# A change to a kernel

A Trainium2 kernel in raw Bass. Each change is traced through the code before it is run; then its result is given, and at the end why.

## The inputs

The reference program's inputs, by name, type and shape:

~~~text
x: float32 [32, 64, 256]
ctx_2048: float32 [32, 64, 256]
mask_BxS2_ik0: int32 [32, 64]
L0_xattn_q_w: float32 [256, 256]
L0_xattn_q_b: float32 [256]
L0_xattn_kv_w: float32 [256, 512]
L0_xattn_kv_b: float32 [512]
L0_xattn_out_w: float32 [256, 256]
L0_xattn_out_b: float32 [256]
L0_xattn_postnorm_w: float32 [256]
L0_xattn_mlp_w1: float32 [256, 1024]
L0_xattn_mlp_b1: float32 [1024]
L0_xattn_mlp_w2: float32 [1024, 256]
L0_xattn_mlp_b2: float32 [256]
L1_xattn_ln1_w: float32 [256]
L1_xattn_ln1_b: float32 [256]
L1_xattn_ln2_w: float32 [256]
L1_xattn_ln2_b: float32 [256]
L1_xattn_maa_x: float32 [256]
L1_xattn_maa_w: float32 [256]
L1_xattn_maa_k: float32 [256]
L1_xattn_maa_v: float32 [256]
L1_xattn_maa_r: float32 [256]
L1_xattn_maa_g: float32 [256]
L1_xattn_maa_w1: float32 [256, 160]
L1_xattn_maa_w2: float32 [5, 32, 256]
L1_xattn_time_decay: float32 [256]
L1_xattn_decay_w1: float32 [256, 64]
L1_xattn_decay_w2: float32 [64, 256]
L1_xattn_faaaa: float32 [32, 8, 1]
L1_xattn_Wr: float32 [256, 256]
L1_xattn_Wk: float32 [256, 256]
L1_xattn_Wv: float32 [256, 256]
L1_xattn_Wg: float32 [256, 256]
L1_xattn_Wo: float32 [256, 256]
L1_xattn_gn_w: float32 [256]
L1_xattn_gn_b: float32 [256]
L1_xattn_fmaa_k: float32 [256]
L1_xattn_fmaa_r: float32 [256]
L1_xattn_fWk: float32 [256, 256]
L1_xattn_fWr: float32 [256, 256]
L1_xattn_fWv: float32 [256, 256]
~~~

## The kernel

This version passes the check below. Parts that the changes do not touch are left out, as marked.

~~~python
from contextlib import ExitStack
import numpy as np
import concourse.bass as bass
from concourse import mybir
B, L, C = 32, 64, 256
KEYS = 2 * L
NH0, DH = 16, 16
NH1, S = 32, 8
F = 4 * C
MAA = 5
DM, DD = 32, 64
P = 128
H = C // P
GB = 4
T = GB * L
TT = T // P
GROUPS = B // GB
R = 4
NS = (GB // 2) * R
FC = F // P
EPS0, EPS1 = 1e-6, 1e-5
MASKED = -1e30
BANK_USES = [
    ["q", "v1", "s1", "s3", "s5", "s7", "out", "m2"],
    ["k0", "s0", "s2", "s4", "s6", "norm", "m3"],
    ["k1", "p0", "p2", "p4", "p5", "p7", "m0", "mlp"],
    ["v0", "p1", "p3", "o0", "p6", "o1", "m1"],
    ["xa", "mix1", "mix4", "decay2", "g", "vr0", "vr3", "vr6", "rstd"],
    ["maa", "mix2", "decay1", "v", "vc", "vr1", "vr4", "vr7", "wo"],
    ["mix0", "mix3", "k", "r", "bonus", "vr2", "vr5", "var"],
    ["y", "xc", "fk", "fr", "fv"],
]
BANK_OF = {use: (b, k, len(uses)) for b, uses in enumerate(BANK_USES) for k, use in enumerate(uses)}
SETUP = 7
def build(nc, io):
    f32, f32r = mybir.dt.float32, mybir.dt.float32r
    bf16, i32 = mybir.dt.bfloat16, mybir.dt.int32
    ALU, ACT, AX = mybir.AluOpType, mybir.ActivationFunctionType, mybir.AxisListType
    mult, add, sub, amax = ALU.mult, ALU.add, ALU.subtract, ALU.max
# ... lines 40 to 45 stand in the diff
        w1 = sb("w1", [P, H, F])
        w2 = sb("w2", [P, FC, C])
        maa_w1 = sb("maa_w1", [P, H, MAA * DM])
        maa_w2 = sb("maa_w2", [P, C])
        maa_w2g = sb("maa_w2g", [DM, C])
        decay_w1 = sb("decay_w1", [P, H, DD])
        decay_w2 = sb("decay_w2", [DD, C])
        wr, wk, wv, wg, wo, fwk, fwr, fwv = (
            sb(n, [P, H, C]) for n in ("wr", "wk", "wv", "wg", "wo", "fwk", "fwr", "fwv"))
        cols = sb("cols", [P, 19, H])
        (QB, KB, POST, LN1W, LN1B, LN2W, LN2B, MAAX, MAA0, TD, U, GNW, GNB, FMK, FMR) = (
            0, 1, 2, 3, 4, 5, 6, 7, 8, 13, 14, 15, 16, 17, 18)
        b1 = sb("b1", [P, FC])
        rows = sb("rows", [P, 3, C])
        VB, OB, B2 = 0, 1, 2
# ... lines 61 to 69 left out
        power = sb("power", [P, TT])
        ones = sb("ones", [P, P], bf16)
        mask_i = sb("mask_i", [P, GB, L], i32)
        mask = sb("mask", [P, GB, KEYS], bf16)
        s0 = sb("s0", [P, GROUPS, S, H * GB])
        edge = sb("edge", [P, GROUPS, 2, H * GB])
# ... lines 76 to 82 stand in the diff
        nmax = sb("nmax", [P, NS, 4])
        den = sb("den", [P, NS, 4])
        rden = sb("rden", [P, NS, 4])
        prob = sb("prob", [P, 4, 4, KEYS])
        prob_T = sb("prob_T", [P, GB // 2, R, 4, P])
        att_T = sb("att_T", [P, H, T])
        nrm, res = (prob[:, i, :, :].rearrange("p j (a c) -> p (j a) c", a=1).rearrange(
# ... lines 90 to 104 stand in the diff
        th, thg = sb("th", [P, T]), sb("thg", [DM, T])
        mixed = sb("mixed", [P, MAA, H, T])
        d1 = sb("d1", [DD, T])
        w_sh = sb("w_sh", [P, H, GB, L])
        k1, r1 = sb("k1", [P, H, GB, L]), sb("r1", [P, H, GB, L])
        v_hi, v_lo = sb("v_hi", [P, H * T], f32r), sb("v_lo", [P, H * T], f32r)
        gate = sb("gate", [P, H, T])
        ew = gate[:, :, :].rearrange("p h (b l) -> p h b l", l=L)
# ... lines 113 to 116 left out
        rs = sb("rs", [P, NR, H * T])
        yc = sb("yc", [P, H, T])
        sq = ruk
# ... lines 120 to 125 stand in the diff
        bank_full = [sem(f"bank_full{b}") for b in range(8)]
        bank_free = [sem(f"bank_free{b}") for b in range(8)]
        def psum(use):
            return bank[BANK_OF[use][0]]
        def first(g):
            return isinstance(g, int) and g == 0
        def full(eng, use, g):
            b, k, n = BANK_OF[use]
            eng.wait_ge(bank_full[b], g * n + (k + 1))
        def room(eng, use, g):
            b, k, n = BANK_OF[use]
            if not first(g) or k:
                eng.wait_ge(bank_free[b], g * n + k)
        def taken(eng, use, g):
            b, k, n = BANK_OF[use]
            eng.wait_ge(bank_free[b], g * n + (k + 1))
        def filled(ins, use):
            ins.then_inc(bank_full[BANK_OF[use][0]], 1)
        def freed(ins, use):
            ins.then_inc(bank_free[BANK_OF[use][0]], 1)
        l0_w, l1_w, small_w = sem("l0_w"), sem("l1_w"), sem("small_w")
        mask_in, mask_done = sem("mask_in"), sem("mask_done")
        h_in, x_in, out_done = sem("h_in"), sem("x_in"), sem("out_done")
        setup = sem("setup")
        nmax_done = sem("nmax_done")
        rden_done = sem("rden_done")
# ... lines 152 to 160 stand in the diff
        sq_done, newton_done, gwide_done, z2_done, z_done = sem("sq_done"), sem("newton_done"), sem("gwide_done"), sem("z2_done"), sem("z_done")
        vhi_done, l1_const = sem("vhi_done"), sem("l1_const")
        xkr_done, kk_done, o_done = sem("xkr_done"), sem("kk_done"), sem("o_done")
        def seqs(ap):
            return ap.rearrange("p (a l) -> p a l", l=L)
        blk = ctx.enter_context(nc.Block())
        L0_LOADS = [(q_w, "q_w"), (k_w, "k_w"), (v_w, "v_w")]
        L0_LATER = [(ident, "ident"), (out_w, "out_w"), (w1, "w1"), (w2, "w2")]
        SMALL = [(b1, "b1"), (rows, "rows"), (cols, "cols"), (parity, "parity")]
        L1_LOADS = [(maa_w1, "maa_w1"), (maa_w2, "maa_w2"), (maa_w2g, "maa_w2g"), (decay_w1, "decay_w1"),
                    (decay_w2, "decay_w2"), (wr, "wr"), (wk, "wk"), (wv, "wv"), (wg, "wg"), (wo, "wo"),
                    (fwk, "fwk"), (fwr, "fwr"), (fwv, "fwv"), (block, "block"), (mean16, "mean16"), (fold, "fold"),
                    (kv[:, 0:2, :, :].rearrange("p s a l -> p (s a l)"), "rep"),
                    (kv[:, 2, 0:2, :].rearrange("p a l -> p (a l)"), "centre"), (s0, "s0"), (edge, "edge")]
        @blk.sync
# ... lines 176 to 182 stand in the diff
                if not first(g):
                    sp.wait_ge(mask_done, g)
                sp.dma_start(mask_i[:, :, :], io["mask"][:, bass.ds(g * GB, GB), :].broadcast_to([P, GB, L])).then_inc(mask_in, 16)
            def load_x(g):
                if not first(g):
                    taken(sp, "out", g - 1)
                sp.dma_start(x_tok[:, :, :], io["x"][bass.ds(g * T, T), :].rearrange(
                    "(t p) c -> p t c", p=P)).then_inc(x_in, 16)
            def store(g):
                sp.wait_ge(o_done, g + 1)
                sp.dma_start(io["out"][bass.ds(g * T, T), :].rearrange("(t p) c -> p t c", p=P),
                             o[:, :, :]).then_inc(out_done, 16)
            for dst, name in L0_LOADS:
                sp.dma_start(dst[:, :, :], io[name]).then_inc(l0_w, 16)
# ... lines 197 to 199 left out
            for dst, name in L0_LATER:
                sp.dma_start(dst[:], io[name]).then_inc(l0_w, 16)
# ... lines 202 to 204 left out
            with sp.Fori(2, GROUPS) as i:
# ... lines 206 to 209 left out
            for g in range(GROUPS - 2, GROUPS):
                store(g)
            sp.wait_ge(out_done, 16 * GROUPS)
        @blk.tensor
        def _(pe):
            mm = nc.tensor.matmul
            def project_T(use, w, x, g):
                room(pe, use, g)
                for m in range(H):
                    for k in range(H):
# ... lines 220 to 234 stand in the diff
                    for h in range(H):
                        last = nc.tensor.transpose(psum(use)[:, h * T + t * P:h * T + (t + 1) * P],
                                                   x[:, t, h * P:(h + 1) * P], ident[:, :])
                filled(last, use)
            def q_proj(g):
                pe.wait_ge(h_in, g * 16 + 16)
                room(pe, "q", g)
                for m in range(H):
                    for k in range(H):
# ... lines 244 to 264 stand in the diff
                    taken(pe, "q", g)
                    taken(pe, "k0", g)
                    taken(pe, "k1", g)
                    pe.wait_ge(mask_done, g + 1)
                room(pe, f"s{n}", g)
                out = psum(f"s{n}")
                for j in range(4):
                    b, h = 2 * bp + j // 2, j % 2
                    mm(out[:, j * P:(j + 1) * P], q_T[32 * r:32 * r + 32, h, b, :, :],
                       k_T[32 * r:32 * r + 32, h, b, :], start=j == 0, stop=False, skip_group_check=True)
                filled(mm(out[:, :], ones[32 * r:32 * r + 1, :], mask[32 * r:32 * r + 1, 2 * bp:2 * bp + 2, :]
                          .unsqueeze(2).broadcast_to([1, 2, H, KEYS]), start=False, stop=True,
                          skip_group_check=True), f"s{n}")
            def turn_probs(n, g):
                pe.wait_ge(prob_done, g * NS + n + 1)
                room(pe, f"p{n}", g)
# ... lines 281 to 298 left out
            def out_proj(g):
                taken(pe, "o1", g)
                project_tok("out", att_T, out_w, g)
            def turn_norm(g):
                pe.wait_ge(nrm_done, g + 1)
                turn("norm", nrm, g)
            def mlp_up(n, g):
                if n == 0:
                    taken(pe, "norm", g)
                room(pe, f"m{n}", g)
                for j in range(2):
                    c = (2 * n + j) * P
                    for k in range(H):
                        last = mm(psum(f"m{n}")[:, j * T:(j + 1) * T], w1[:, k, c:c + P], n_T[:, k, :],
                                  start=k == 0, stop=k == H - 1)
# ... lines 314 to 324 stand in the diff
                room(pe, "maa", g)
                for k in range(H):
                    mm(psum("maa")[:, 0:T], maa_w1[:, k, 0:P], xx[:, k, :], start=k == 0, stop=k == H - 1)
                for k in range(H):
                    last = mm(psum("maa")[0:DM, T:2 * T], maa_w1[:, k, P:P + DM], xx[:, k, :],
                              start=k == 0, stop=k == H - 1)
                filled(last, "maa")
            def mix(f, g):
                if f == 0:
                    taken(pe, "maa", g)
                room(pe, f"mix{f}", g)
# ... lines 336 to 379 left out
            def variance(g):
# ... lines 381 to 383 left out
                for t in range(TT):
                    for h in range(H):
                        c = (t * H + h) * n
                        last = mm(psum("var")[:, c:c + n], sq[:, h, t * P:(t + 1) * P], mean16[:, :],
                                  start=True, stop=True)
                filled(last, "var")
            def turn_rstd(g):
                pe.wait_ge(gwide_done, g + 1)
                room(pe, "rstd", g)
                for t in range(TT):
                    for h in range(H):
                        last = nc.tensor.transpose(psum("rstd")[:, h * T + t * P:h * T + (t + 1) * P],
                                                   g_wide[:, t, h * P:(h + 1) * P], ident[:, :])
                filled(last, "rstd")
            def w_out(g):
# ... lines 399 to 405 stand in the diff
                project_T("fk", fwk, xk2, g)
            def ffn_value(g):
                pe.wait_ge(kk_done, g + 1)
# ... lines 409 to 427 stand in the diff
                    if a and n == R + 3: attend(0, g0)
                if b: bonus_sum(g1); v_rep(0, g1); v_rep(1, g1)
                if a: attend(1, g0)
                if b: v_rep(2, g1)
                if a: out_proj(g0)
                for t in range(S):
# ... lines 434 to 446 stand in the diff
            pe.wait_ge(l1_w, 16 * len(L1_LOADS))
            pe.wait_ge(l1_const, 2)
            both(1, 0, None)
            with pe.Fori(2, GROUPS) as i:
                both(i, i - 1, i - 2)
            both(None, GROUPS - 1, GROUPS - 2)
            both(None, None, GROUPS - 1)
        @blk.scalar
        def _(act):
            fn = nc.scalar.activation
            def q_out(g):
                full(act, "q", g)
                for h in range(H):
                    for par in range(2):
# ... lines 461 to 471 stand in the diff
                    last = fn(prob[:, n % 4, j, :], psum(f"s{n}")[:, j * P:(j + 1) * P], ACT.Exp,
# ... lines 473 to 478 stand in the diff
            def squares(g):
                taken(act, "out", g)
                for t in range(TT):
                    last = fn(nrm[:, t, :], res[:, t, :], ACT.Square, accum_out=ss[:, t:t + 1])
                last.then_inc(ss_done, 1)
            def norm_T(g):
                full(act, "norm", g)
                for h in range(H):
                    last = fn(n_T[:, h, :], psum("norm")[:, h * T:(h + 1) * T], ACT.Identity,
                              scale=cols[:, POST, h:h + 1])
                freed(last, "norm")
            def gelu(n, g):
                full(act, f"m{n}", g)
                for j in range(2):
                    c = 2 * n + j
                    last = fn(hid[:, c, :], psum(f"m{n}")[:, j * T:(j + 1) * T], ACT.Gelu_apprx_tanh,
                              bias=b1[:, c:c + 1])
# ... lines 496 to 503 left out
            def decays(g):
                full(act, "decay2", g)
                for h in range(H):
                    last = fn(ew[:, h, :, :], seqs(psum("decay2")[:, h * T:(h + 1) * T]), ACT.Exp,
                              bias=cols[:, TD, h:h + 1])
                freed(last, "decay2")
                taken(act, "decay2", g)
                fn(w_sh[:, :, :, 1:L].rearrange("p h b l -> p (h b) l"),
                   ew[:, :, :, 0:L - 1].rearrange("p h b l -> p (h b) l"), ACT.Exp, scale=-1.0).then_inc(w_done, 1)
# ... lines 513 to 515 left out
            def v_high(g):
                full(act, "v", g)
                fn(v_hi[:, :], psum("v")[:, :], ACT.Copy).then_inc(vhi_done, 1)
            def gate_tanh(g):
                full(act, "g", g)
                act.wait_ge(w_done, g + 1)
                fn(gate[:, :, :], psum("g")[:, :], ACT.Tanh, scale=0.5).then_inc(tg_done, 1)
            def y_square(g):
                taken(act, "y", g)
                fn(sq[:, :, :], yc[:, :, :], ACT.Square).then_inc(sq_done, 1)
            def relu_square(g):
                full(act, "fk", g)
                freed(fn(kk[:, :, :], psum("fk")[:, :], ACT.Relu), "fk")
                taken(act, "fk", g)
                fn(kk[:, :, :], kk[:, :, :], ACT.Square).then_inc(kk_done, 1)
            def recept_tanh(g):
                full(act, "fr", g)
# ... lines 533 to 543 stand in the diff
                    if b and n == 7: keep("r", r1[:, :, :, :], g1)
                    if b and n == 8: gate_tanh(g1); keep("vc", v_c[:, :], g1)
                    if a and n >= 3 and n % 2: probs_T(n - 3, g0)
                if a: squares(g0); norm_T(g0)
                if a:
                    for n in range(FC // 2): gelu(n, g0)
                if b: y_square(g1)
            for dst, name in SMALL:
                act.dma_start(dst[:], io[name]).then_inc(small_w, 16)
            for dst, name in L1_LOADS:
                act.dma_start(dst[:], io[name]).then_inc(l1_w, 16)
            act.wait_ge(small_w, 16 * len(SMALL))
            act.wait_ge(setup, SETUP)
            both(0, None, None)
            both(1, 0, None)
            with act.Fori(2, GROUPS) as i:
                both(i, i - 1, i - 2)
            both(None, GROUPS - 1, GROUPS - 2)
            both(None, None, GROUPS - 1)
# ... lines 563 to 574 stand in the diff
            def normalise(n, g):
                pool.wait_ge(rden_done, g * NS + n + 1)
                p = prob[:, n % 4, :, :]
                tt(p, p, rden[:, n, :].unsqueeze(2).broadcast_to([P, 4, KEYS]), mult).then_inc(prob_done, 1)
            def rms_power(g):
# ... lines 580 to 587 stand in the diff
                nc.gpsimd.tensor_copy(kv[:, :, :, 0], s0[:, bass.ds(g, 1), :, :].rearrange(
                    "p g s a -> p (g s) a")).then_inc(s0_done, 1)
            def add_xa(f, g):
                taken(pool, f"mix{f}", g)
                m = mixed[:, f, :, :].rearrange("p h (b l) -> p (h b) l", l=L)
                tt(m, m, xa[:, :, :, 1:L + 1].rearrange("p h b l -> p (h b) l"), add).then_inc(mixed_done, 1)
            def read_state(t, g):
                if t == 0:
                    taken(pool, "r", g)
# ... lines 597 to 606 stand in the diff
                if b: read_state(0, g1); read_state(1, g1); read_state(2, g1)
# ... lines 608 to 624 stand in the diff
            def v_out(g):
                for n in range(2):
                    full(dve, f"v{n}", g)
                    for j in range(2):
                        last = tt(v_z[:, 2 * n + j, :, 0:4:3, :],
                                  psum(f"v{n}")[:, j * C:(j + 1) * C].rearrange("p (r a d) -> p r a d", a=2, d=DH),
                                  rows[:, VB, :].rearrange("p (r a d) -> p r a d", a=2, d=DH), add)
                    freed(last, f"v{n}")
            def mask_row(g):
                dve.wait_ge(mask_in, g * 16 + 16)
                full(dve, "v1", g)
                ts(mask[:, :, 0:L], mask_i[:, :, :], 0, MASKED, ALU.is_equal, mult).then_inc(mask_done, 1)
            def row_max(n, g):
                full(dve, f"s{n}", g)
                nc.vector.tensor_reduce(nmax[:, n, :], psum(f"s{n}")[:, :].rearrange("p (j k) -> p j k", j=4),
                                        AX.X, amax, negate=True).then_inc(nmax_done, 1)
            def reciprocals(n, g):
                taken(dve, f"s{n}", g)
                nc.vector.reciprocal(rden[:, n, :], den[:, n, :]).then_inc(rden_done, 1)
            def probs_T(n, g):
                full(dve, f"p{n}", g)
                freed(nc.vector.tensor_copy(prob_T[:, n // R, n % R, :, :],
                                            psum(f"p{n}")[:, :].rearrange("p (j q) -> p j q", j=4)), f"p{n}")
            def att_out(bp, g):
                full(dve, f"o{bp}", g)
                freed(nc.vector.tensor_copy(att_T[:, :, bp * P:(bp + 1) * P],
                                            psum(f"o{bp}")[:, 0:H * P].rearrange("p (h q) -> p h q", h=H)), f"o{bp}")
            def residual(use, dst, x, x_done, g):
# ... lines 653 to 659 stand in the diff
            def rms_norm(g):
                dve.wait_ge(rms_done, g + 1)
                taken(dve, "out", g)
                for t in range(TT):
                    last = ts(nrm[:, t, :], res[:, t, :], rms[:, t:t + 1], None, mult)
                last.then_inc(nrm_done, 1)
            def ln_stats(i, x, x_use, g):
# ... lines 667 to 700 stand in the diff
                for h in range(H):
                    last = lerp(xx, xa, sx, MAAX, h)
                last.then_inc(xx_done, 1)
            def mix_m(f, g):
                full(dve, f"mix{f}", g)
                for h in range(H):
                    last = stt(mixed[:, f, h, :], psum(f"mix{f}")[:, h * T:(h + 1) * T], cols[:, MAA0 + f, h:h + 1],
                               sx[:, h, :, :].rearrange("p b l -> p (b l)"), add, mult)
                freed(last, f"mix{f}")
            def v_low(g):
                dve.wait_ge(vhi_done, g + 1)
                freed(tt(v_lo[:, :], psum("v")[:, :], v_hi[:, :].bitcast(f32), sub), "v")
            def gate_out(g):
                dve.wait_ge(tg_done, g + 1)
                freed(stt(gate[:, :, :].rearrange("p h t -> p (h t)"), gate[:, :, :].rearrange("p h t -> p (h t)"),
# ... lines 716 to 722 left out
            def bonus_out(g):
                taken(dve, "vc", g)
                full(dve, "bonus", g)
                freed(tt(bonus[:, :], psum("bonus")[:, :], v_c[:, :], mult), "bonus")
            def scan(t, g):
                full(dve, f"vr{t}", g)
                if t == 0:
                    dve.wait_ge(w_done, g + 1)
                    dve.wait_ge(s0_done, g + 1)
                freed(tt(kv[:, t, :, 1:L], k1[:, :, :, 0:L - 1].rearrange("p h b l -> p (h b) l"),
                         psum(f"vr{t}")[:, :].rearrange("p (a l) -> p a l", l=L)[:, :, 0:L - 1], mult), f"vr{t}")
                if not first(g) or t >= NR:
                    dve.wait_ge(rs_done, g * S + (t - NR + 1 if t >= NR else 0))
                taken(dve, f"vr{t}", g)
                nc.vector.tensor_tensor_scan(state[:, t % NR, :], w_sh[:, :, :, :].rearrange("p h b l -> p (h b l)"),
                                             kv[:, t, :, :].rearrange("p a l -> p (a l)"), 0.0, mult,
                                             add).then_inc(state_done, 1)
# ... lines 740 to 746 left out
            def widen(g):
                taken(dve, "var", g)
                ts(g_rstd[:, :].bitcast(i32), gv[:, :].bitcast(i32), -0.5, float(0x5f3759df), mult,
                   add).then_inc(newton_done, 1)
                for n in range(3):
                    k = g * 10 + 3 * n
                    dve.wait_ge(newton_done, k + 1)
                    tt(g_t[:, :], g_rstd[:, :], g_rstd[:, :], mult).then_inc(newton_done, 1)
# ... lines 755 to 757 left out
                    stt(g_rstd[:, :], g_t[:, :], 1.5, g_rstd[:, :], add, mult).then_inc(newton_done, 1)
                dve.wait_ge(newton_done, g * 10 + 10)
                nc.vector.tensor_copy(g_wide[:, :, :].rearrange("p t (n s) -> p (t n) s", s=S),
                                      g_rstd[:, :].unsqueeze(2).broadcast_to([P, TT * NH1, S])
                                      ).then_inc(gwide_done, 1)
            def group_norm(g):
                full(dve, "rstd", g)
                freed(tt(z[:, :, :].rearrange("p h t -> p (h t)"), psum("rstd")[:, :],
                         yc[:, :, :].rearrange("p h t -> p (h t)"), mult), "rstd")
                taken(dve, "rstd", g)
                for h in range(H):
                    last = ts(z[:, h, :], z[:, h, :], gn_half[:, 0, h:h + 1], gn_half[:, 1, h:h + 1], mult, add)
                last.then_inc(z2_done, 1)
                dve.wait_ge(z2_done, g + 1)
                taken(dve, "g", g)
                tt(z[:, :, :], z[:, :, :], gate[:, :, :], mult).then_inc(z_done, 1)
# ... lines 774 to 780 stand in the diff
                taken(dve, "fr", g)
                freed(stt(tr[:, :, :].rearrange("p t c -> p (t c)"), tr[:, :, :].rearrange("p t c -> p (t c)"), 1.0,
                          psum("fv")[:, :], add, mult), "fv")
                if not first(g):
# ... lines 785 to 813 stand in the diff
                if a: rms_norm(g0)
                if b:
                    for t in range(5, S): scan(t, g1)
# ... lines 817 to 832 stand in the diff
            nc.vector.memset(ones[:, :], 1.0).then_inc(setup, 1)
            nc.vector.memset(power[:, :], -0.5).then_inc(setup, 1)
            dve.wait_ge(small_w, 16 * len(SMALL))
            ts(gn_half[:, :, :], cols[:, GNW:GNB + 1, :], 0.5, None, mult).then_inc(setup, 1)
            for par in range(2):
# ... lines 838 to 853 stand in the diff
    at = (p[None, :] % S == np.arange(S)[:, None]).astype(np.float32)
    return {
# ... lines 856 to 863 left out
def kernel(**inputs):
# ... lines 865 to 875 left out
    h_T = h.reshape(GROUPS, GB, KEYS, H, P).transpose(0, 4, 3, 1, 2)
# ... lines 877 to 880 left out
    edge = ctx[:, 0:2, :].reshape(GROUPS, GB, 2, H, P).transpose(4, 0, 2, 3, 1)
# ... lines 882 to 909 left out
~~~

## The check

Each version is built for the chip and then run in the instruction-level simulator with its race detector on. The run must end, and the outputs must be finite and agree with the reference within bounds. A version can fail by a data race, a semaphore race, a deadlock, NaN or inf, wrong values, a read of memory that it has not written, or a refusal by the build. The simulator fills memory that was never written with NaN and refuses most reads of bytes that still belong to an earlier tile.

## Change 1, to the kernel above

~~~diff
--- before.py
+++ after.py
@@ -40,6 +40,8 @@
     with ExitStack() as ctx:
         def sb(name, shape, dt=f32):
             return ctx.enter_context(nc.sbuf_tensor(name, shape, dt))
+        def seqs_of_halves(t):
+            return t[:, :, :].rearrange("p h (b l) -> p h b l", l=L)
         def sem(name):
             return ctx.enter_context(nc.semaphore(name))
         q_w, k_w, v_w, out_w = (sb(n, [P, H, C]) for n in ("q_w", "k_w", "v_w", "out_w"))
@@ -76,7 +78,8 @@
         kv = sb("kv", [P, S, H * GB, L])
         h_T = sb("h_T", [P, H, GB, KEYS])
         x_tok = sb("x_tok", [P, TT, C])
-        x_ob, x_b2 = x_tok, sb("x_b2", [P, TT, C])
+        x_ob = x_tok
+        x1 = sb("x1", [P, 2, TT, C])
         q_T = sb("q_T", [P, H, GB, 2, L])
         k_T = sb("k_T", [P, H, GB, KEYS])
         v_z = sb("v_z", [P, GB, H * R, 4, DH])
@@ -90,15 +93,14 @@
             "p (t m) c -> p t (m c)", t=TT) for i in (0, 1))
         n_T = prob[:, 2, :, :].rearrange("p (h m) c -> p h (m c)", h=H)
         ss, ssm, rms = sb("ss", [P, TT]), sb("ssm", [P, TT]), sb("rms", [P, TT])
-        hid = sb("hid", [P, FC, T])
-        x1 = sb("x1", [P, TT, C])
+        hid = prob_T[:, :, :, :, :].rearrange("p b r j q -> p (b r j q)").rearrange("p (c t) -> p c t", t=T)
         x2 = sb("x2", [P, TT, C])
         stats = sb("stats", [P, 2, TT, 6])
         carrier = sb("carrier", [1, 1])
         mv = sb("mv", [P, 2, TT, 2])
         vare, rstd = sb("vare", [P, 2, TT]), sb("rstd_ln", [P, 2, TT])
         xh, xh2 = sb("xh", [P, TT, C]), sb("xh2", [P, TT, C])
-        xa = sb("xa", [P, H, GB, L + 1])
+        xa, xc = sb("xa", [P, H, GB, L + 1]), sb("xc", [P, H, GB, L + 1])
         g_wide = xh
         sx = sb("sx", [P, H, GB, L])
         xx = sb("xx", [P, H, T])
@@ -120,6 +122,7 @@
         gv, g_rstd, g_t = (sb(n, [P, TT * NH1]) for n in ("gv", "g_rstd", "g_t"))
         z = sb("z", [P, H, T])
         xk2, xr2 = sb("xk2", [P, H, T]), sb("xr2", [P, H, T])
+        sc = seqs_of_halves(xr2)
         kk = z
         tr, o = xh2, sb("o", [P, TT, C])
         bank = [ctx.enter_context(nc.psum_tensor(f"bank{b}", [P, 512], f32)) for b in range(8)]
@@ -152,9 +155,9 @@
         prob_done = sem("prob_done")
         xob_done, xb2_done = sem("xob_done"), sem("xb2_done")
         ss_done, ssm_done, rms_done, nrm_done = sem("ss_done"), sem("ssm_done"), sem("rms_done"), sem("nrm_done")
-        stat_done, mv_done = sem("stat_done"), sem("mv_done")
-        vare_done, rstd_done, xh_done = sem("vare_done"), sem("rstd_done"), sem("xh_done")
-        edge_done, sx_done, xx_done = sem("edge_done"), sem("sx_done"), sem("xx_done")
+        stat_done, mv_done, vare_done, rstd_done, xh_done, edge_done, sx_done = (
+            [sem(f"{n}{i + 1}_done") for i in range(2)] for n in ("stat", "mv", "vare", "rstd", "xh", "edge", "sx"))
+        xx_done = sem("xx_done")
         mixed_done = sem("mixed_done")
         w_done, tg_done, ruk_done = sem("w_done"), sem("tg_done"), sem("ruk_done")
         s0_done, state_done, rs_done = sem("s0_done"), sem("state_done"), sem("rs_done")
@@ -176,7 +179,7 @@
         def _(sp):
             def load_h(g):
                 if not first(g):
-                    full(sp, "v1", g - 1)
+                    full(sp, "k1", g - 1)
                 sp.dma_start(h_T[:, :, :, :], io["h_T"][bass.ds(g, 1), :, :].rearrange(
                     "g p (h b k) -> p (g h) b k", h=H, b=GB)).then_inc(h_in, 16)
             def load_mask(g):
@@ -220,15 +223,13 @@
                         last = mm(psum(use)[:, m * T:(m + 1) * T], w[:, k, m * P:(m + 1) * P], x[:, k, :],
                                   start=k == 0, stop=k == H - 1)
                 filled(last, use)
-            def project_tok(use, x, w, g, chunks=H, tiles=range(TT)):
-                if tiles[0] == 0:
-                    room(pe, use, g)
-                for t in tiles:
-                    for k in range(chunks):
+            def project_tok(use, x, w, g):
+                room(pe, use, g)
+                for t in range(TT):
+                    for k in range(H):
                         last = mm(psum(use)[:, t * C:(t + 1) * C], x[:, k, t * P:(t + 1) * P], w[:, k, :],
-                                  start=k == 0, stop=k == chunks - 1)
-                if tiles[-1] == TT - 1:
-                    filled(last, use)
+                                  start=k == 0, stop=k == H - 1)
+                filled(last, use)
             def turn(use, x, g):
                 room(pe, use, g)
                 for t in range(TT):
@@ -244,21 +245,19 @@
                         last = mm(psum("q")[:, m * T:(m + 1) * T], q_w[:, k, m * P:(m + 1) * P],
                                   h_T[:, k, :, L:KEYS], start=k == 0, stop=k == H - 1)
                 filled(last, "q")
-            def k_proj(g):
-                for m in range(H):
-                    room(pe, f"k{m}", g)
+            def k_proj(m, g):
+                room(pe, f"k{m}", g)
+                for k in range(H):
+                    last = mm(psum(f"k{m}")[:, :], k_w[:, k, m * P:(m + 1) * P], h_T[:, k, :, :],
+                              start=k == 0, stop=k == H - 1)
+                filled(last, f"k{m}")
+            def v_proj(n, g):
+                room(pe, f"v{n}", g)
+                for j in range(2):
                     for k in range(H):
-                        last = mm(psum(f"k{m}")[:, :], k_w[:, k, m * P:(m + 1) * P], h_T[:, k, :, :],
+                        last = mm(psum(f"v{n}")[:, j * C:(j + 1) * C], h_T[:, k, 2 * n + j, :], v_w[:, k, :],
                                   start=k == 0, stop=k == H - 1)
-                    filled(last, f"k{m}")
-            def v_proj(g):
-                for n in range(2):
-                    room(pe, f"v{n}", g)
-                    for j in range(2):
-                        for k in range(H):
-                            last = mm(psum(f"v{n}")[:, j * C:(j + 1) * C], h_T[:, k, 2 * n + j, :], v_w[:, k, :],
-                                      start=k == 0, stop=k == H - 1)
-                    filled(last, f"v{n}")
+                filled(last, f"v{n}")
             def scores(n, g):
                 bp, r = n // R, n % R
                 if n == 0:
@@ -314,11 +313,16 @@
                 filled(last, f"m{n}")
             def mlp_down(t, g):
                 if t == 0:
-                    for n in range(FC // 2):
-                        taken(pe, f"m{n}", g)
-                project_tok("mlp", hid, w2, g, FC, [t])
+                    room(pe, "mlp", g)
+                for k in range(FC):
+                    if t == 0 and k % 2 == 0:
+                        taken(pe, f"m{k // 2}", g)
+                    last = mm(psum("mlp")[:, t * C:(t + 1) * C], hid[:, k, t * P:(t + 1) * P], w2[:, k, :],
+                              start=k == 0, stop=k == FC - 1)
+                if t == TT - 1:
+                    filled(last, "mlp")
             def turn_xa(g):
-                pe.wait_ge(xh_done, g * 2 + 1)
+                pe.wait_ge(xh_done[0], g + 1)
                 turn("xa", xh, g)
             def maa(g):
                 pe.wait_ge(xx_done, g + 1)
@@ -399,7 +403,7 @@
                 pe.wait_ge(z_done, g + 1)
                 project_tok("wo", z, wo, g)
             def turn_xc(g):
-                pe.wait_ge(xh_done, g * 2 + 2)
+                pe.wait_ge(xh_done[1], g + 1)
                 turn("xc", xh2, g)
             def ffn_key(g):
                 pe.wait_ge(xkr_done, g + 1)
@@ -409,19 +413,22 @@
                 project_tok("fv", kk, fwv, g)
             def both(g0, g1, g2):
                 a, b, c = (g is not None for g in (g0, g1, g2))
-                if a: q_proj(g0); k_proj(g0)
-                if c: turn_xc(g2)
-                if a: v_proj(g0)
+                if a: q_proj(g0); k_proj(0, g0)
+                if c: w_out(g2)
+                if a: v_proj(0, g0)
                 if b: turn_xa(g1)
-                if c: ffn_key(g2); project_tok("fr", xr2, fwr, g2)
+                if a: v_proj(1, g0); k_proj(1, g0)
                 if b: maa(g1)
-                if c: ffn_value(g2)
                 for n in range(NS + 3):
                     if a and n < NS: scores(n, g0)
                     if b and n < MAA: mix(n, g1)
+                    if c and n == 1: turn_xc(g2)
+                    if c and n == 3: ffn_key(g2)
                     if b and n == 4: decay1(g1)
+                    if c and n == 4: project_tok("fr", xr2, fwr, g2)
                     if b and n == 5: proj("v", 2, wv, g1)
                     if b and n == 6: proj("k", 1, wk, g1); decay2(g1)
+                    if c and n == 7: ffn_value(g2)
                     if b and n == 7: proj("r", 3, wr, g1)
                     if b and n == 8: proj("g", 4, wg, g1); v_centred(g1)
                     if a and n >= 3: turn_probs(n - 3, g0)
@@ -434,13 +441,13 @@
                     if b:
                         y_sum(t, g1)
                         if t + 3 < S: v_rep(t + 3, g1)
-                    if a and t == 2: turn_norm(g0)
-                    if a and t >= 4: mlp_up(t - 4, g0)
+                    if a and t == 3: turn_norm(g0)
+                    if a and 4 <= t < 7: mlp_up(t - 4, g0)
+                    if a and t == 6: mlp_up(3, g0)
+                if a: mlp_down(0, g0)
                 if b: variance(g1)
-                if a: mlp_down(0, g0)
+                if a: mlp_down(1, g0)
                 if b: turn_rstd(g1)
-                if a: mlp_down(1, g0)
-                if b: w_out(g1)
             pe.wait_ge(l0_w, 16 * (len(L0_LOADS) + len(L0_LATER)))
             pe.wait_ge(setup, SETUP)
             both(0, None, None)
@@ -461,11 +468,10 @@
                         last = fn(q_T[:, h, :, par, :], seqs(psum("q")[:, h * T:(h + 1) * T]), ACT.Identity,
                                   bias=q_bias[:, h, par:par + 1], scale=parity[:, par:par + 1])
                 freed(last, "q")
-            def k_out(g):
-                for m in range(H):
-                    full(act, f"k{m}", g)
-                    freed(fn(k_T[:, m, :, :], psum(f"k{m}")[:, :].rearrange("p (b k) -> p b k", b=GB),
-                             ACT.Identity, bias=cols[:, KB, m:m + 1]), f"k{m}")
+            def k_out(m, g):
+                full(act, f"k{m}", g)
+                freed(fn(k_T[:, m, :, :], psum(f"k{m}")[:, :].rearrange("p (b k) -> p b k", b=GB),
+                         ACT.Identity, bias=cols[:, KB, m:m + 1]), f"k{m}")
             def exps(n, g):
                 act.wait_ge(nmax_done, g * NS + n + 1)
                 for j in range(4):
@@ -473,6 +479,8 @@
                               bias=nmax[:, n, j:j + 1], accum_out=den[:, n, j:j + 1])
                 freed(last, f"s{n}")
             def probs_T(n, g):
+                if n == 0 and not first(g):
+                    full(act, "mlp", g - 1)
                 full(act, f"p{n}", g)
                 freed(fn(prob_T[:, n // R, n % R, :, :], psum(f"p{n}")[:, :].rearrange("p (j q) -> p j q", j=4),
                          ACT.Copy), f"p{n}")
@@ -533,11 +541,12 @@
                 freed(fn(tr[:, :, :], psum("fr")[:, :], ACT.Tanh, scale=0.5), "fr")
             def both(g0, g1, g2):
                 a, b, c = (g is not None for g in (g0, g1, g2))
-                if a: q_out(g0); k_out(g0)
-                if c: relu_square(g2); recept_tanh(g2)
+                if a: q_out(g0); k_out(0, g0); k_out(1, g0)
                 if b: maa_tanh(g1)
                 for n in range(NS + 3):
                     if a and n < NS: exps(n, g0)
+                    if c and n == 3: relu_square(g2)
+                    if c and n == 4: recept_tanh(g2)
                     if b and n == 4: decay_tanh(g1)
                     if b and n == 5: v_high(g1)
                     if b and n == 6: keep("k", k1[:, :, :, :], g1); decays(g1)
@@ -563,12 +572,12 @@
         @blk.gpsimd
         def _(pool):
             tt = nc.gpsimd.tensor_tensor
-            def residuals(g):
+            def residuals(g, par):
                 pool.wait_ge(x_in, g * 16 + 16)
-                if not first(g):
-                    taken(pool, "mlp", g - 1)
-                for dst, row, done in ((x_b2, B2, xb2_done), (x_ob, OB, xob_done)):
-                    tt(dst[:, :, :], x_tok[:, :, :], rows[:, row, :].unsqueeze(1).broadcast_to([P, TT, C]),
+                if not (isinstance(g, int) and g < 2):
+                    taken(pool, "wo", g - 2)
+                for dst, row, done in ((x1[:, par, :, :], B2, xb2_done), (x_ob[:, :, :], OB, xob_done)):
+                    tt(dst, x_tok[:, :, :], rows[:, row, :].unsqueeze(1).broadcast_to([P, TT, C]),
                        add).then_inc(done, 1)
                     if row == B2:
                         pool.wait_ge(xb2_done, g + 1)
@@ -580,8 +589,8 @@
                 pool.wait_ge(ssm_done, g + 1)
                 tt(rms[:, :], ssm[:, :], power[:, :], ALU.pow).then_inc(rms_done, 1)
             def ln_power(i, g):
-                pool.wait_ge(vare_done, g * 2 + i + 1)
-                tt(rstd[:, i, :], vare[:, i, :], power[:, :], ALU.pow).then_inc(rstd_done, 1)
+                pool.wait_ge(vare_done[i], g + 1)
+                tt(rstd[:, i, :], vare[:, i, :], power[:, :], ALU.pow).then_inc(rstd_done[i], 1)
             def first_states(g):
                 if not first(g):
                     pool.wait_ge(state_done, g * S)
@@ -597,10 +606,12 @@
                 pool.wait_ge(state_done, g * S + t + 1)
                 tt(rs[:, t % NR, :], r1[:, :, :, :].rearrange("p h b l -> p (h b l)"), state[:, t % NR, :],
                    mult).then_inc(rs_done, 1)
-            def both(g0, g1, g2):
+            def both(g0, g1, g2, par):
                 a, b = g0 is not None, g1 is not None
-                if b: ln_power(0, g1); first_states(g1)
-                if a: residuals(g0)
+                if b: ln_power(0, g1)
+                if g2 is not None: ln_power(1, g2)
+                if b: first_states(g1)
+                if a: residuals(g0, par)
                 for n in range(NS + 1):
                     if b and n < MAA: add_xa(n, g1)
                     if a and n >= 1: normalise(n - 1, g0)
@@ -608,17 +619,17 @@
                 if a: rms_power(g0)
                 if b:
                     for t in range(3, S): read_state(t, g1)
-                    ln_power(1, g1)
             pool.wait_ge(small_w, 16 * len(SMALL))
             pool.wait_ge(setup, SETUP)
-            both(0, None, None)
+            both(0, None, None, 0)
             pool.wait_ge(l1_w, 16 * len(L1_LOADS))
             pool.wait_ge(l1_const, 2)
-            both(1, 0, None)
-            with pool.Fori(2, GROUPS) as i:
-                both(i, i - 1, i - 2)
-            both(None, GROUPS - 1, GROUPS - 2)
-            both(None, None, GROUPS - 1)
+            both(1, 0, None, 1)
+            with pool.Fori(2, GROUPS, 2) as i:
+                both(i, i - 1, i - 2, 0)
+                both(i + 1, i, i - 1, 1)
+            both(None, GROUPS - 1, GROUPS - 2, 0)
+            both(None, None, GROUPS - 1, 1)
         @blk.vector
         def _(dve):
             tt, ts, stt = nc.vector.tensor_tensor, nc.vector.tensor_scalar, nc.vector.scalar_tensor_tensor
@@ -653,7 +664,7 @@
                 if x_done is not None:
                     dve.wait_ge(x_done, g + 1)
                 full(dve, use, g)
-                freed(tt(dst[:, :, :], psum(use)[:, :].rearrange("p (t c) -> p t c", t=TT), x[:, :, :], add), use)
+                freed(tt(dst, psum(use)[:, :].rearrange("p (t c) -> p t c", t=TT), x, add), use)
             def rms_mean(g):
                 dve.wait_ge(ss_done, g + 1)
                 ts(ssm[:, :], ss[:, :], 1.0 / C, EPS0, mult, add).then_inc(ssm_done, 1)
@@ -667,34 +678,34 @@
                 taken(dve, x_use, g)
                 for t in range(TT):
                     last = nc.vector.bn_stats(stats[:, i, t, :], x[:, t, :])
-                last.then_inc(stat_done, 1)
-                dve.wait_ge(stat_done, g * 2 + i + 1)
+                last.then_inc(stat_done[i], 1)
+                dve.wait_ge(stat_done[i], g + 1)
                 nc.vector.memset(carrier[:, :], 0.0)
                 for t in range(TT):
                     last = nc.vector.bn_aggr(mv[:, i, t, :], stats[:, i, t, :])
-                last.then_inc(mv_done, 1)
-                dve.wait_ge(mv_done, g * 2 + i + 1)
-                ts(vare[:, i, :], mv[:, i, :, 1], EPS1, None, add).then_inc(vare_done, 1)
+                last.then_inc(mv_done[i], 1)
+                dve.wait_ge(mv_done[i], g + 1)
+                ts(vare[:, i, :], mv[:, i, :, 1], EPS1, None, add).then_inc(vare_done[i], 1)
             def ln_norm(i, x, dst, g):
-                dve.wait_ge(rstd_done, g * 2 + i + 1)
+                dve.wait_ge(rstd_done[i], g + 1)
                 for t in range(TT):
                     last = ts(dst[:, t, :], x[:, t, :], mv[:, i, t, 0:1], rstd[:, i, t:t + 1], sub, mult)
-                last.then_inc(xh_done, 1)
+                last.then_inc(xh_done[i], 1)
             def shifted(i, use, x, d, w, bias, g):
                 full(dve, use, g)
                 nc.vector.tensor_copy(x[:, :, :, 0].rearrange("p h b -> p (h b)"),
                                       edge[:, bass.ds(g, 1), 1 - i, :].rearrange("p g a -> p (g a)")
-                                      ).then_inc(edge_done, 1)
+                                      ).then_inc(edge_done[i], 1)
                 for h in range(H):
                     last = ts(x[:, h, :, 1:L + 1], seqs(psum(use)[:, h * T:(h + 1) * T]), cols[:, w, h:h + 1],
                               cols[:, bias, h:h + 1], mult, add)
                 freed(last, use)
-                dve.wait_ge(edge_done, g * 2 + i + 1)
+                dve.wait_ge(edge_done[i], g + 1)
                 taken(dve, use, g)
                 tt(d[:, :, :, :].rearrange("p h b l -> p (h b) l"),
                    x[:, :, :, 0:L].rearrange("p h b l -> p (h b) l"),
-                   x[:, :, :, 1:L + 1].rearrange("p h b l -> p (h b) l"), sub).then_inc(sx_done, 1)
-                dve.wait_ge(sx_done, g * 2 + i + 1)
+                   x[:, :, :, 1:L + 1].rearrange("p h b l -> p (h b) l"), sub).then_inc(sx_done[i], 1)
+                dve.wait_ge(sx_done[i], g + 1)
             def lerp(dst, x, d, col, h):
                 return stt(seqs(dst[:, h, :]), d[:, h, :, :], cols[:, col, h:h + 1], x[:, h, :, 1:L + 1], mult, add)
             def maa_in(g):
@@ -774,7 +785,7 @@
             def ffn_in(g):
                 for dst, col in ((xk2, FMK), (xr2, FMR)):
                     for h in range(H):
-                        last = lerp(dst, xa, sx, col, h)
+                        last = lerp(dst, xc, sc, col, h)
                 last.then_inc(xkr_done, 1)
             def out(g):
                 full(dve, "fv", g)
@@ -785,29 +796,35 @@
                     dve.wait_ge(out_done, g * 16)
                 taken(dve, "fv", g)
                 stt(o[:, :, :], tr[:, :, :], 0.5, x2[:, :, :], mult, add).then_inc(o_done, 1)
-            def both(g0, g1, g2):
+            def both(g0, g1, g2, par):
                 a, b, c = (g is not None for g in (g0, g1, g2))
                 if c:
-                    shifted(1, "xc", xa, sx, LN2W, LN2B, g2)
-                    ffn_in(g2)
+                    if not first(g2):
+                        dve.wait_ge(o_done, g2)
+                    residual("wo", x2[:, :, :], x1[:, par, :, :], None, g2)
+                if b: ln_norm(0, x1[:, 1 - par, :, :], xh, g1)
+                if c: ln_stats(1, x2, "wo", g2)
                 if b:
-                    ln_norm(0, x1, xh, g1)
                     shifted(0, "xa", xa, sx, LN1W, LN1B, g1)
                     maa_in(g1)
+                if c: ln_norm(1, x2, xh2, g2)
                 if a: v_out(g0); mask_row(g0)
-                if c: out(g2)
                 for n in range(NS + 3):
                     if a and n < NS: row_max(n, g0)
                     if b and n < MAA: mix_m(n, g1)
+                    if c and n == 1:
+                        shifted(1, "xc", xc, sc, LN2W, LN2B, g2)
+                        ffn_in(g2)
                     if a and 1 <= n <= NS: reciprocals(n - 1, g0)
                     if b and n == 5: v_low(g1)
                     if b and n == 8: gate_out(g1); r_u_k(g1)
+                    if c and n == 8: out(g2)
                     if a and n >= 3 and n % 2 == 0: probs_T(n - 3, g0)
                     if a and n == 8: att_out(0, g0)
-                if b: bonus_out(g1); scan(0, g1); scan(1, g1)
+                if b: bonus_out(g1); scan(0, g1)
                 if a: att_out(1, g0)
-                if b: scan(2, g1)
-                if a: residual("out", res, x_ob, xob_done, g0)
+                if b: scan(1, g1); scan(2, g1)
+                if a: residual("out", res, x_ob[:, :, :], xob_done, g0)
                 if b: scan(3, g1)
                 if a: rms_mean(g0)
                 if b: scan(4, g1)
@@ -817,16 +834,9 @@
                     y_out(g1)
                     var_out(g1)
                     widen(g1)
-                    group_norm(g1)
-                    if not first(g1):
-                        dve.wait_ge(o_done, g1)
-                    residual("wo", x2, x1, None, g1)
-                    ln_stats(1, x2, "wo", g1)
-                    ln_norm(1, x2, xh2, g1)
-                if a:
-                    if b: taken(dve, "wo", g1)
-                    residual("mlp", x1, x_b2, xb2_done, g0)
-                    ln_stats(0, x1, "mlp", g0)
+                if a: residual("mlp", x1[:, par, :, :], x1[:, par, :, :], xb2_done, g0)
+                if b: group_norm(g1)
+                if a: ln_stats(0, x1[:, par, :, :], "mlp", g0)
             nc.vector.memset(w_sh[:, :, :, 0], 0.0).then_inc(setup, 1)
             nc.vector.memset(v_z[:, :, :, :, :], 0.0).then_inc(setup, 1)
             nc.vector.memset(mask[:, :, L:KEYS], 0.0).then_inc(setup, 1)
@@ -838,16 +848,17 @@
                 last = ts(q_bias[:, :, par], cols[:, QB, :], parity[:, par:par + 1], None, mult)
             last.then_inc(setup, 1)
             dve.wait_ge(setup, SETUP)
-            both(0, None, None)
+            both(0, None, None, 0)
             dve.wait_ge(l1_w, 16 * len(L1_LOADS))
             nc.vector.tensor_copy(rep[:, :, :], kv[:, 0:2, :, :].rearrange("p s a l -> p (s a l)")
                                   .rearrange("p (t m) -> p t m", t=S)).then_inc(l1_const, 1)
             nc.vector.tensor_copy(centre[:, :], kv[:, 2, 0:2, :].rearrange("p a l -> p (a l)")).then_inc(l1_const, 1)
-            both(1, 0, None)
-            with dve.Fori(2, GROUPS) as i:
-                both(i, i - 1, i - 2)
-            both(None, GROUPS - 1, GROUPS - 2)
-            both(None, None, GROUPS - 1)
+            both(1, 0, None, 1)
+            with dve.Fori(2, GROUPS, 2) as i:
+                both(i, i - 1, i - 2, 0)
+                both(i + 1, i, i - 1, 1)
+            both(None, GROUPS - 1, GROUPS - 2, 0)
+            both(None, None, GROUPS - 1, 1)
 def shape_constants():
     p = np.arange(P)
     same = (p[:, None] // S == p[None, :] // S).astype(np.float32)
~~~

### Trace

**Step 1. Hunks in order.**
- `seqs_of_halves` is a new view helper.
- `x_b2` goes and `x1` becomes `[P, 2, TT, C]`. `hid` becomes a view of `prob_T`. `xc` is new, and `sc` is a view of `xr2`.
- The layer-norm semaphores become pairs, one per norm.
- SP: `load_h` waits for `k1` instead of `v1`.
- PE: `k_proj` and `v_proj` are split, `w_out` moves to stage c, and xc, fk, fr and fv move into the n loop. `mlp_down` waits per chunk and turn_norm and mlp_up are rescheduled.
- ACT: `k_out` is split, `probs_T` waits for `mlp` of g-1, and `relu_square` and `recept_tanh` move to n = 3 and 4.
- Pool: `residuals` takes `par` and waits for `wo` of g-2; `ln_power(1)` moves to stage c; the Fori step is 2.
- DVE: residual wo, norm 1, `shifted(1)` and `out` move; the loop step is 2; the wait `if b: taken(dve, "wo", g1)` is gone.

**Step 2. Space and views.** `x1` costs 4096 bytes per partition, the same as old `x1` plus `x_b2`. `hid` frees 8 × 256 × 4 = 8192 bytes and `xc` adds 2 × 4 × 65 × 4 = 2080, so SBUF use falls. `prob_T` holds 2·4·4·128 = 4096 elements, so the view has 16 chunks of 256; `hid` uses chunks 0 to 7, which is `prob_T[:, 0]`. Both are f32. Seven more semaphores are a small growth.

**Step 3. `load_h`.** Is `k1` the last reader of `h_T`? PE issues q, k0, v0, v1, k1, and matmuls complete in program order, as the Trainium skill's TensorE page states. `full(sp, "k1", g - 1)` therefore covers all five.

**Step 4. Bank order.** Bank 5 ends with wo: `w_out(g2)` is issued before `maa(g1)`, whose `room` asks bank_free[5] >= g1·9, so wo of g2 is freed first. Bank 7 needs y, xc, fk, fr, fv: y(g2) comes in the previous trip, the other four at n = 1, 3, 4, 7, then y(g1). Banks 0 to 3 keep their listed order, with k1 still ahead of p0. The counts hold.

**Step 5. Parity of `x1`.** GROUPS = 8, so the Fori takes i = 2, 4, 6 and covers groups 2 to 7. With par 0, g0 = i writes half 0, `ln_norm` for i-1 reads half 1, and residual wo for i-2 reads half 0. The tail calls pair 7 and 6 with par 0, and 7 with par 1; both match. Pool overwrites a half only after `taken(pool, "wo", g - 2)`, and DVE adds into it after `xb2_done`. This replaces the removed `taken(dve, "wo", g1)`.

**Step 6. `hid` over `prob_T`.** GELU writes follow m0, which PE issues after both attends, so the probabilities have been read. In the next group ACT's p0 waits for `full(act, "mlp", g - 1)`. DVE writes p1 and p3 into the same half; its own `residual("mlp", ...)` waited for that bank in the previous trip. Both writers are covered.

**Step 7. Cycles.** At the trip's start, `turn_xa` needs `ln_norm(0)`, which follows residual wo, which needs `w_out`, already issued. Pool's `ln_power(1, g2)` needs `vare_done[1]` from `ln_stats(1)`, which precedes `shifted(0)` on DVE. `turn_xc` at n = 1 needs `ln_norm(1)`, ahead of the DVE loop. DVE's `shifted(1)` at n = 1 needs xc, and of DVE's work PE up to there needs only what comes earlier. ffn_key at n = 3 needs `xkr_done`; ACT meets fk after exps(3). `out(g2)` at n = 8 needs fv from n = 7, and y_sum(0) comes later still.

Late in the trip, turn_norm at t = 3 needs `rms_norm`, after scan(4), whose vr4 is issued at t = 1. `mlp_down(0)` needs GELUs that precede `y_square`; variance then follows `y_square`. No cycle appears in the printed lines.

**Step 8. `z`, `xh`, `xc`, `x2`.** `kk` is `z`: fk follows wo on PE, so ACT's write follows the read of z. `g_wide` is `xh`: group_norm waited for rstd before `ln_norm(0)` overwrites it. `xc` is rewritten after the xc bank fills, behind `xkr_done` of the earlier group. `x2` is rewritten behind `dve.wait_ge(o_done, g2)`; the reader there is DVE's own `out`, so that line orders a DVE read before a DVE write.

**Step 9. `sc` over `xr2`.** `shifted(1, "xc", xc, sc, ...)` writes `xr2` and ends with `dve.wait_ge(sx_done[1], g + 1)`, so the difference has landed. `ffn_in` then issues four instructions: xk2 h=0 (reads sc h=0), xk2 h=1 (reads sc h=1), xr2 h=0 (writes the bytes of sc h=0), xr2 h=1 (writes those of sc h=1). Only the last increments `xkr_done`. Values in program order are right: each xr2 element is read and replaced by the same instruction, after xk2 has used it.

Does anything order the xk2 reads before the xr2 writes? No increment is attached to the xk2 instructions, and no wait stands between the two passes of the loop. Before this change the destinations were separate from `sx`, so no such pair existed.

**Step 10. Is queue order enough?** The VectorE page of the Trainium skill says that the drain is no data-visibility fence and that a following operation which is not held starts earlier. Its measured case is read after write; for write after read it does not say.

The kernel spends waits on that very kind of pair: Pool's `pool.wait_ge(xb2_done, g + 1)` before rewriting `x_tok`, ACT's `w_done` wait before `gate` replaces `ew`, DVE's `o_done` wait before `x2`, and the removed `taken(dve, "wo", g1)` before `x1`. Each orders an engine's own read before its own write. In `ffn_in` the pair stands with no semaphore, in every group.

**Step 11. Weighing.** Step 9 is the one access pair found without an ordering wait; if the detector demands completion order within an engine, it reports the pair in the first stage-c trip, group 0. If it accepts FIFO order for write after read, the values are correct and the version would pass. Slots, banks, parity and cycles close. The forecast is a data race on `xr2`, held with moderate confidence.

Verdict before the run: it fails with a data race (chance of passing: 45 in 100).

### Result

The version passed the check.

## Why change 1 passed

A near version failed with a data race:

~~~text
RaceCondition: Single-core race (core 0)
WRITE(h_T) without proper synchronization with prior op READ(h_T) which is PE instruction #15, but this WRITE is only synchronized with PE instructions through #14. The current op is SDMA packets on HWDGE queue of SP (qSPDynamicHW) engines 0,1,2,3,4,5,6,7,8,9,10,11,12,13,14,15 (#10 on engine 0).
Prior Instruction I-140 :  PE Matmult out=[dt.float32@bank2_set:[[512, 128], [1, 512]]] in=[dt.float32@h_T_set:[[1024, 128], [1, 512]], dt.float32@k_w_set+128:[[512, 128], [1, 128]]] start_tensor_calc=True stop_tensor_calc=False tile_size=(128, 128) tile_position=(0, 0) 
[cut]
~~~

From that version to this one:

~~~diff
--- before.py
+++ after.py
@@ -180,5 +180,5 @@
             def load_h(g):
                 if not first(g):
-                    full(sp, "v1", g - 1)
+                    full(sp, "k1", g - 1)
                 sp.dma_start(h_T[:, :, :, :], io["h_T"][bass.ds(g, 1), :, :].rearrange(
                     "g p (h b k) -> p (g h) b k", h=H, b=GB)).then_inc(h_in, 16)
~~~

One place that can break is the reload of `h_T`. The split of `k_proj` and `v_proj` makes `k1` the last projection that reads it: PE now issues q, k0, v0, v1, k1. SP's DMA overwrites the single buffer `h_T`, so it must wait for the last reader. `full(sp, "k1", g - 1)` does that. Matmuls complete in program order, as the Trainium skill's TensorE page says, so the increment on the last k1 matmul covers the earlier reads.

The near version kept `full(sp, "v1", g - 1)`. In group 0 the printed order gives 4 matmuls for q, 2 for k0, 4 for v0 and 4 for v1, which is 14. The message says the write is synchronized "through #14", while the read is "PE instruction #15". That instruction writes `bank2` from `k_w_set+128` with start true and stop false: the first matmul of k1, the first use in the third `BANK_USES` list. The pair is named outright.

In the kernel before the change, `k_proj` ran whole before `v_proj`, so v1 was the last reader and the old wait was enough. The deciding rule, that a DMA's overwrite must wait for the last read, comes from the message and the code.

The trace in hindsight. Steps 10 and 11 went wrong. Step 9 read the code rightly, since no semaphore orders that pair; it asked "Does anything order the xk2 reads before the xr2 writes?" and step 11 forecast a race. Step 10 assumed that this read followed by this write needs a semaphore because the kernel waits in some such places. Those waits do not show that the `xr2` pair needs one.

The PSUM page of the Trainium skill calls the VectorE queue strict FIFO, and the measured hazard cited in step 10 is read after write. The kernel before the change already had a related, weaker pair: `ffn_in` reads `xa` in `lerp(dst, xa, sx, col, h)`, and `shifted(0, "xa", xa, sx, ...)` rewrites it. No DVE wait on `xkr_done` stands between; only a later DVE instruction's completion links them. The run shows that this checker accepts the `xr2` pair. It settles nothing about a chip, and the page does not state the write-after-read case outright.

Step 3 closed the `h_T` risk correctly, with the right order.

To carry over. When matmuls that share an input buffer are reordered, find the new last reader and check that the DMA refilling the buffer waits on that one. Do not call a VectorE read followed by a VectorE write of the same bytes a checker race merely because no semaphore stands between them, when, as in `ffn_in`, the writing instruction itself reads and replaces exactly those bytes.
